# A change to a kernel

A Trainium2 kernel in raw Bass. Each change is traced through the code before it is run; then its result is given, and at the end why.

## The inputs

From the reference program:

~~~python
kernel_name = 'mk_gnn_resnorm_d2_gnn_r8_3687d6'
~~~

The reference program's inputs, by name, type and shape:

~~~text
x: float32 [12500, 64]
src: int32 [200000]
dst: int32 [200000]
edge_attr_64: float32 [200000, 64]
edge_weight: float32 [200000]
L1_gnn_WQ: float32 [64, 64]
L1_gnn_bQ: float32 [64]
L1_gnn_WK: float32 [64, 64]
L1_gnn_bK: float32 [64]
L1_gnn_WE: float32 [64, 64]
L1_gnn_bE: float32 [64]
L1_gnn_WV: float32 [64, 64]
L1_gnn_bV: float32 [64]
~~~

## The kernel

This version passes the check below. Parts that the changes do not touch are left out, as marked.

~~~python
import math
from contextlib import ExitStack
import concourse.bass as bass
from concourse import mybir
F32 = mybir.dt.float32
BF16 = mybir.dt.bfloat16
I32 = mybir.dt.int32
U32 = mybir.dt.uint32
ALU = mybir.AluOpType
ACT = mybir.ActivationFunctionType
AX = mybir.AxisListType.X
P = 128
# ... lines 13 to 17 left out
GE = GT * P
# ... lines 19 to 21 left out
NB = 10
ROUND = 12582912.0
TILES = 1568
PAIRS = TILES // 2
RUN = 8
DENSE_TILES = 1088
DENSE_COLS = 6144
SUM_TILES = 140
# ... lines 30 to 36 stand in the diff
ROWS = 6
DENSE_ITERS = 78
# ... lines 39 to 47 stand in the diff
LN_BLOCKS = 14
KVQ_BLOCKS = 7
EDGE_BUFS = 6
KV_BUFS = 4
BASE_TURNS = 24
PUT_BUFS = 3
ARENA = 30720
QUART = 32
SPAN = P // QUART + 1
class Chain:
    def __init__(self, eng, sem, base=0):
        self.eng, self.sem, self.base, self.n = eng, sem, base, 0
    def __call__(self, ins):
        self.n += 1
        ins.then_inc(self.sem, 1)
        self.eng.wait_ge(self.sem, self.base + self.n)
def general(nc, ctx, sem, x, src, dst, edge_attr, edge_weight, WQ, bQ, WK, bK, WE, bE, WV, bV, out):
    N, D = x.shape
    E = src.shape[0]
    DH = D // HEADS
    NJ = -(-N // P // (2 * NB)) * 2 * NB
# ... lines 69 to 71 left out
    NT = P * NJ
# ... lines 73 to 75 left out
    EP = NCH * CE
    NQ = EP // GE
    QB = -(-NQ // P)
# ... lines 79 to 88 left out
    edge_rows = nc.dram_tensor("edge_rows", [EP + P, D], F32).ap()
# ... lines 90 to 101 left out
    x_sb = sb("x_sb", [P, NJ * D])
    u_sb = sb("u_sb", [P, NJ * D])
# ... lines 104 to 126 left out
    ones = sb("ones", [P, NJ])
# ... lines 128 to 133 left out
    first = sb("first", [P, 1])
# ... lines 135 to 142 left out
    prev_nat, dst_f, prev_f = nat_f[:, 0].bitcast(I32), nat_f[:, 1], nat_f[:, 2]
    src_f = sums[:, :, :].rearrange("p a e -> p (a e)")[:, 0:QB * GE].rearrange("p (r i) -> p r i", i=GE)
# ... lines 145 to 148 left out
    src_hi, src_lo, dst_hi, dst_lo = (digits[:, a] for a in range(4))
    HOT = 2 * P + 3 * NJ
    HB = 4
# ... lines 152 to 190 left out
    class EdgeSems:
        def __init__(self, name, parts):
            def one(what):
                return sem(f"{what}_{name}")
            def pair(what):
                return [sem(f"{what}_{name}{b}") for b in range(2)]
# ... lines 197 to 213 left out
    S_ATT = EdgeSems("att", 1)
# ... lines 215 to 249 left out
    def run_sp(sp):
        sp.wait_ge(cleared, 1)
        for a, nat in ((src, src_nat), (dst, dst_nat), (edge_weight, w_nat)):
            full = (QB - 1) * P
            sp.dma_start(nat[:, 0:QB - 1, :], a[0:full * GE].rearrange("(r p i) -> p r i", p=P, i=GE)).then_inc(loaded_e, 16)
            sp.dma_start(nat[0:QF - full, QB - 1, :], a[full * GE:QF * GE].rearrange("(p i) -> p i", i=GE)).then_inc(loaded_e, 16)
            sp.dma_start(nat[QF - full:QF - full + 1, QB - 1, 0:REST], a[QF * GE:E].rearrange("(p i) -> p i", p=1)).then_inc(loaded_e, 16)
# ... lines 257 to 259 left out
        sp.dma_start(prev_nat[:, 1:QB - 1, :], dst[P * GE - 1:full * GE - 1].rearrange("(r p i) -> p r i", p=P, i=GE)).then_inc(loaded_e, 16)
        sp.dma_start(prev_nat[0:QF - full, QB - 1, :], dst[full * GE - 1:QF * GE - 1].rearrange("(p i) -> p i", i=GE)).then_inc(loaded_e, 16)
        sp.dma_start(prev_nat[QF - full:QF - full + 1, QB - 1, 0:REST], dst[QF * GE - 1:E - 1].rearrange("(p i) -> p i", p=1)).then_inc(loaded_e, 16)
# ... lines 263 to 270 left out
        sp.dma_start(same_rows[0:full * GE].rearrange("(r p i) -> p r i", p=P, i=GE), same_nat[:, 0:QB - 1, :]).then_inc(same_stored, 16)
        sp.dma_start(same_rows[full * GE:NQ * GE].rearrange("(p i) -> p i", i=GE), same_nat[0:NQ - full, QB - 1, :]).then_inc(same_stored, 16)
        sp.wait_ge(cleared, 2)
        for p0, p1 in ((0, 112), (112, NP)):
            sp.dma_start(x_sb[p0:p1, :], x[p0 * NJ:p1 * NJ, :].rearrange("(p j) f -> p (j f)", j=NJ)).then_inc(loaded_x, 16)
        def zero_ends(S, F):
            rows, half = edge_rows, P // 2
            end = rows.shape[0] - P
            for b in range(2):
                sp.dma_start(rows[end + b * half:end + (b + 1) * half, :], zeros[0:half, 0:D]).then_inc(S.rows_stored[b], 16)
        def load_same(S, b, at):
            rows = P if S is S_ATT else D
# ... lines 283 to 412 left out
    def run_act(act):
# ... lines 414 to 420 left out
        size = (EP + NT) * D // (4 * P)
# ... lines 422 to 495 left out
    def run_dve(dve):
        v = nc.vector
        link = Chain(dve, vec_pre)
# ... lines 499 to 512 left out
        for a, to in ((0, src_pf), (1, dst_pf), (2, w_p[:, 0:NT_TILES])):
            to_v = to.rearrange("p (q u) -> p u q", u=GT)
            for r in range(QB):
                rows = min(P, NQ - r * P)
# ... lines 517 to 730 left out
    def run_pe(pe):
# ... lines 732 to 742 left out
        for nat in (src_f, dst_f, w_nat):
            for r in range(QB):
                rows = min(P, NQ - r * P)
# ... lines 746 to 846 left out
def window_starts(E, N, top):
    runs, low = [], 0
    for s in range(0, PAIRS, RUN):
        at = (s + RUN / 2) * 2 * P / E
        slope = round(2 * N * at * 2 * P / E)
        first = round(N * at * at - P / 2 - slope * (RUN - 1) / 2)
# ... lines 853 to 859 left out
        low = first + slope * (RUN - 1) if n == RUN else top
    return runs
def pieces(lo, hi, size):
    at = lo
# ... lines 864 to 867 left out
def fast(nc, ctx, sem, run_sem, flag, flag_ready, x, src, dst, edge_attr, edge_weight, WQ, bQ, WK, bK, WE, bE, WV, bV, out):
    N, D = x.shape
# ... lines 870 to 872 left out
    NB = -(-N // P)
    NT = NB * P
    LAST = N - (NB - 1) * P
    NQ = TILES // 4
    QB = -(-NQ // P)
# ... lines 878 to 881 left out
    RUNS = window_starts(E, N, NT - P)
    BASE = [first + slope * r for _, n, first, slope in RUNS for r in range(n)]
    assert len(BASE) == PAIRS and all(a <= b <= a + P for a, b in zip(BASE, BASE[1:])) and BASE[-1] + P >= NT
    assert BASE[DENSE_TILES // 2 - 1] + P <= DENSE_COLS
    GROUPS = -(-DENSE_COLS // GROUP)
    WIDTH = [min(GROUP, DENSE_COLS - g * GROUP) for g in range(GROUPS)]
# ... lines 888 to 891 left out
    SPILL_ROWS = SPILL * P
    GROUP_NODES = [HALF if g else NT for g in range(GROUPS)]
    GROUP_ROW = [TRASH_ROWS + sum(GROUP_NODES[:g]) + g * SPILL_ROWS for g in range(GROUPS)]
    DENSE_ROWS = GROUP_ROW[-1] + GROUP_NODES[-1] + SPILL_ROWS
    FOLD_TILES = DENSE_TILES - SUM_TILES
    assert TRASH_ROWS * GROUP >= DENSE_TILES * P and sum(n for n, near in CHUNKS[:SUM_CHUNKS]) * STREAMS == SUM_TILES
    assert BASE[(SUM_TILES - 1) // 2] + P <= GROUP
    DENSE_BLOCKS = DENSE_COLS // P
# ... lines 900 to 913 left out
    x_sb = sb("x_sb", [P, NB * D])
    u_sb = sb("u_sb", [P, NB * D])
    src_idx = sb("src_idx", [P, TILES], I32)
    w_tab = sb("w_tab", [P, TILES])
    rel = sb("rel", [P, TILES])
    ident = sb("ident", [P, P])
    halves = sb("halves", [P, D])
    iota_f = sb("iota_f", [P, P])
    prior = sb("prior", [P, 2 * P])
    earlier = prior[:, P:2 * P]
    blank = sb("blank", [P, GROUP])
    ones = sb("ones", [P, P])
    spare = sb("spare", [P, STREAMS])
# ... lines 927 to 932 left out
    bad = sb("bad", [P, 7])
    bad_all = sb("bad_all", [1, 4])
# ... lines 935 to 938 left out
    arena = sb("arena", [P, ARENA])
    banks = ctx.enter_context(nc.psum_tensor("banks", [P, 8, 512], F32))
# ... lines 941 to 953 left out
    carve = Carver()
    base = carve(TILES)
    src_f = carve(TILES)
    dst_f = carve(TILES)
# ... lines 958 to 964 stand in the diff
    dst_step = carve(TILES)
    key = carve(DENSE_TILES)
    dense_idx = carve(DENSE_TILES, dt=I32)
    add_idx = carve(DENSE_TILES, dt=I32)
    add_w = carve(DENSE_TILES)
    repeats = carve(STREAMS)
    keep = carve(STREAMS, dt=I32)
# ... lines 972 to 978 stand in the diff
    quarters = carve(QUART)
    deg_sums = junk.rearrange("p s e -> p (s e)")[:, 0:4 * NB]
    same_before = carve(FOLD_TILES)
    trash = carve(FOLD_TILES)
    nth_tile = carve(FOLD_TILES)
    fold_keep = carve(STREAMS, LOAD_ROUNDS[1], dt=I32)
    fold_else = carve(STREAMS, LOAD_ROUNDS[1], dt=I32)
    spill_top = carve(8)
    spill_no = carve(8)
    spill_count = carve(2)
    spill_slot = carve(SPILL, 8)
    spill_at = carve(8, 3)
    spill_list = carve(SPILL, 3)
    spill_edge = carve(SPILL, dt=I32)
    spill_dst = carve(SPILL, dt=I32)
    spill_w = carve(SPILL)
    spill_row = carve(SPILL, 2)
# ... lines 996 to 1005 stand in the diff
    src_nf, dst_nf, key_nf = nat_f[:, 0], nat_f[:, 1], nat_f[:, 2]
    low_ni = nat_f[:, 0].bitcast(I32)
    carve = Carver()
    agg = carve(AGG)
    ring = carve(SLOTS, GROUP)
# ... lines 1011 to 1019 left out
    carve = Carver()
# ... lines 1021 to 1036 left out
    carve.at = edges_end
    x1T = carve(2, KVQ_BLOCKS * P)
    kvq = carve(2, KVQ_BLOCKS, 3 * D)
    pads_set, consts, nat_loaded, w_loaded = sem("pads_set"), sem("consts"), sem("nat_loaded"), sem("w_loaded")
# ... lines 1041 to 1047 stand in the diff
    spill_hots = sem("spill_hots")
    spill_listed = sem("spill_listed")
    spill_named = sem("spill_named")
    spill_fetched = sem("spill_fetched")
    spill_ready = sem("spill_ready")
    spill_written = sem("spill_written")
    spill_vec = sem("spill_vec")
    spill_gathered = run_sem("spill_gathered")
    planes_act = run_sem("planes_act")
    planes_dve = run_sem("planes_dve")
# ... lines 1058 to 1064 stand in the diff
    rows_loaded = [sem("rows_loaded0"), sem("rows_loaded1")]
    rows_done = sem("rows_done")
    summed = sem("summed")
    adds_ready = sem("adds_ready")
    added = [sem(f"added{s}") for s in range(STREAMS)]
# ... lines 1070 to 1142 left out
    WIN, OFF = windows(DENSE_TILES // 2, ITERS, TPI // 2)
    DONE = finished(WIN, FIRST_BLOCK)
    LOOPS = ITERS + 1
    DUE = [[] for _ in range(LOOPS)]
    DUE_UPTO = [0] * LOOPS
    for i, blocks in enumerate(DONE):
        at = i + 2 if i < ITERS - 3 else ITERS - 1 if i < ITERS - 1 else ITERS
# ... lines 1150 to 1154 left out
    A_WIN, A_OFF = windows(0, ATT, 4)
# ... lines 1156 to 1184 left out
    assert all(sum(1 for m in z if ITEMS[m][0] == "pair") <= PLANES for z in ITEMS_IN)
# ... lines 1186 to 1211 left out
        at = GROUP_ROW[g] + (GROUP_NODES[g] if kind == "spill" else 0) + j * P
        return dense_v[at:at + P, :]
    UPDATES = []
    for i in range(LOOPS):
        late = [b for b in DUE[i] if b >= DENSE_BLOCKS]
# ... lines 1217 to 1220 left out
    assert max(GROUP_AT) < LOOPS
    UPDATED_AT = {}
    for n, (kind, i, what) in enumerate(UPDATES):
        for b in (what if kind == "tail" else GROUP_BLOCKS[what]):
# ... lines 1225 to 1237 stand in the diff
    LOAD_OF = [(n, i) for n, (c, first, m) in enumerate(LOADS) for i in range(m)]
    HOT_BATCHES = TILES // HB
    ADDS_READY, ready = [], 0
    for n, (c, i, m) in enumerate(LOADS):
        ADDS_READY += [ready + 1] * m if c >= SUM_CHUNKS else [ready + 1 + z for z in range(m)]
        ready = ADDS_READY[-1]
# ... lines 1244 to 1251 stand in the diff
        at, rows = GROUP_ROW[g], GROUP_NODES[g] + SPILL_ROWS
        return sp.dma_start(dense_v[at:at + rows, c0:c1].rearrange("(j p) c -> p j c", p=P), blank[:, c0:c1].unsqueeze(1).broadcast_to([P, rows // P, c1 - c0]))
    def setup_sp(sp):
        sp.wait_ge(pads_set, 1)
        for a, nat in ((dst, dst_nat), (src, src_nat), (edge_weight, w_nat)):
            done = w_loaded if a is edge_weight else nat_loaded
            sp.dma_start(nat[:, 0:QB - 1, :], a[0:FULL * GE].rearrange("(r p i) -> p r i", p=P, i=GE)).then_inc(done, 16)
            sp.dma_start(nat[0:QF - FULL, QB - 1, :], a[FULL * GE:QF * GE].rearrange("(p i) -> p i", i=GE)).then_inc(done, 16)
# ... lines 1260 to 1269 stand in the diff
            sp.dma_start(to, of.rearrange("(p f) -> p f", p=1)).then_inc(tables, 16)
        sp.wait_ge(tail_cleared, 1)
        sp.wait_ge(rows_done, ROUNDS)
        sp.dma_start(x_sb[:, 0:(NB - 1) * D].rearrange("p (j f) -> p j f", f=D), x[0:(NB - 1) * P, :].rearrange("(j p) f -> p j f", p=P)).then_inc(x_loaded, 16)
        sp.dma_start(x_sb[0:LAST, (NB - 1) * D:NB * D], x[(NB - 1) * P:N, :]).then_inc(x_loaded, 16)
# ... lines 1275 to 1277 left out
        for a in range(8):
            sp.dma_start(e_bias[:, a, :], bE.partition_broadcast(P)).then_inc(tables, 16)
    def run_sp(sp):
# ... lines 1281 to 1301 left out
        for a in range(ATT):
# ... lines 1303 to 1316 left out
            sp.dma_start(att_buf(a)[:, 0:upto], dst[t0:t0 + upto].partition_broadcast(P)).then_inc(win_loaded[n], 16)
        n_y = 0
        for c in range(NB // LN_BLOCKS):
# ... lines 1320 to 1322 left out
            sp.dma_start(out[j0 * P:whole * P, :].rearrange("(j p) f -> p j f", p=P), u_sb[:, j0 * D:whole * D].rearrange("p (j f) -> p j f", f=D)).then_inc(y_stored, 16)
            n_y += 1
            if whole < j1:
                sp.dma_start(out[whole * P:N, :], u_sb[0:LAST, whole * D:NB * D]).then_inc(y_stored, 16)
                n_y += 1
        sp.wait_ge(y_stored, 16 * n_y)
    def setup_pool(pool):
# ... lines 1330 to 1334 left out
        pool.memset(ones[:, :], 1.0).then_inc(consts, 1)
        pool.wait_ge(consts, 1)
        pool.affine_select(out=ident[:, :], in_=ident[:, :], compare_op=ALU.not_equal, fill=1.0, base=0, pattern=[[-1, P]], channel_multiplier=1)
        pool.affine_select(out=earlier, in_=earlier, compare_op=ALU.is_gt, fill=0.0, base=0, pattern=[[-1, P]], channel_multiplier=1).then_inc(consts, 1)
        pool.iota(trash, pattern=[[P, FOLD_TILES]], base=SUM_TILES * P, channel_multiplier=1, allow_small_or_imprecise_dtypes=True)
        pool.iota(nth_tile, pattern=[[1, FOLD_TILES]], base=1, channel_multiplier=0, allow_small_or_imprecise_dtypes=True)
        pool.iota(spill_no, pattern=[[1, 8]], base=1, channel_multiplier=0, allow_small_or_imprecise_dtypes=True)
# ... lines 1342 to 1344 left out
        for at, n, first, slope in RUNS:
# ... lines 1346 to 1349 left out
        pool.wait_ge(consts, 4)
        pool.affine_select(out=halves[:, :], in_=halves[:, :], compare_op=ALU.not_equal, fill=1.0, base=-D, pattern=[[-1, D]], channel_multiplier=1).then_inc(consts, 1)
        gp = nc.gpsimd
        for r in range(ROUNDS):
# ... lines 1354 to 1363 stand in the diff
            if r == ROUNDS - FETCH_AT:
                pool.wait_ge(spill_named, 1)
                for of, to in ((src, spill_src), (dst, spill_dst), (edge_weight, spill_w)):
                    for b in range(SPILL):
                        gp.indirect_dma_start(out=to[:, b:b + 1], out_offset=None, in_=of.rearrange("(e o) -> e o", o=1),
                                             in_offset=bass.IndirectOffsetOnAxis(ap=spill_edge[:, b:b + 1].bitcast(U32), axis=0)).then_inc(spill_fetched, 16)
            pool.wait_ge(adds_ready, ADDS_READY[r])
            for s, t in enumerate(round_tiles(r)):
                if i and not folded:
                    pool.wait_ge(added[s], 16 * r)
                if not CHUNKS[c][1]:
                    gp.indirect_dma_start(out=dense, out_offset=bass.IndirectOffsetOnAxis(ap=add_idx[:, t:t + 1].bitcast(U32), axis=0),
                                         in_=add_w[:, t:t + 1], in_offset=None, compute_op=ALU.add).then_inc(added[s], 16)
                else:
                    idx = add_idx if folded else dense_idx
                    gp.indirect_dma_start(out=dense, out_offset=bass.IndirectOffsetOnAxis(ap=idx[:, t:t + 1].bitcast(U32), axis=0),
                                         in_=add_w[:, t:t + 1], in_offset=None).then_inc(added[s], 16)
# ... lines 1381 to 1404 left out
        for at, n, first, slope in RUNS:
# ... lines 1406 to 1416 left out
    def setup_act(act):
        act.wait_ge(key_made, 1)
        act.dma_start(key_rows[0:FULL * GE].rearrange("(r p i) -> p r i", p=P, i=GE), key_nf[:, 0:QB - 1, :]).then_inc(key_stored, 16)
        act.wait_ge(key_stored, 16)
        act.wait_ge(nat_copied, 12)
        def load_rows(n):
            c, i, m = LOADS[n]
            size, near = CHUNKS[c]
# ... lines 1425 to 1431 stand in the diff
        for rnd in range(ROUNDS):
# ... lines 1433 to 1440 stand in the diff
                if n >= 2:
                    act.wait_ge(hots_used, n - 1)
                for t in range(HB):
                    col = n * HB + t
                    last = nc.scalar.activation(hot_hw[:, n % 2, t, :], hot_hi[:, n % 2, t, :], ACT.Copy, scale=w_tab[:, col:col + 1])
# ... lines 1446 to 1450 left out
        act.dma_start(node_rows[0].rearrange("(j p) f -> p j f", p=P), u_sb[:, :].rearrange("p (j f) -> p j f", f=D)).then_inc(node_first, 16)
# ... lines 1452 to 1532 left out
        at = P + 8 * BASE_TURNS + a % 2 * 8 * HEADS
# ... lines 1534 to 1538 left out
    def setup_dve(dve):
        v = nc.vector
        link = Chain(dve, pre)
        for nat in (dst_nat, src_nat):
            v.memset(nat[:, QB - 1, :], 0)
        v.memset(w_nat[:, QB - 1, :], 0.0).then_inc(pads_set, 1)
# ... lines 1545 to 1548 left out
        def copy_turned(n, to):
            to_v = to.rearrange("p (q u) -> p u q", u=4)
            for r in range(QB):
                rows = min(P, NQ - r * P)
                m = n * QB + r
                dve.wait_ge(nat_turned, m + 1)
                v.tensor_copy(to_v[:, :, r * P:r * P + rows], banks[:, m % 4, :].rearrange("p (u q) -> p u q", u=4)[:, :, 0:rows]).then_inc(nat_copied, 1)
# ... lines 1556 to 1578 left out
        link(v.tensor_scalar(src_hi[:, d], src_hi[:, d], float(DENSE_ROWS - 1), None, ALU.min))
        link(v.tensor_copy(dense_idx, src_hi[:, d]))
        link(v.tensor_scalar(dense_idx, dense_idx, GROUP.bit_length() - 1, None, ALU.logical_shift_left))
        link(v.tensor_scalar(tmp_i[:, d], dst_i[:, d], GROUP - 1, None, ALU.bitwise_and))
# ... lines 1583 to 1620 stand in the diff
            link(v.tensor_scalar(tmp_i, src_idx[:, :], 7, None, ALU.logical_shift_right))
            link(v.tensor_copy(src_hi, tmp_i))
        def dst_digits():
# ... lines 1624 to 1636 stand in the diff
            dve.wait_ge(consts, 5)
            v.tensor_tensor(quarters, halves[:, 0:QUART], halves[:, QUART:2 * QUART], ALU.add).then_inc(quarters_set, 1)
        iota_ps = banks[:, 7, 0:P]
# ... lines 1640 to 1643 left out
        def hots(n):
            if n >= 2:
                dve.wait_ge(hots_used, n - 1)
            at = slice(n * HB, (n + 1) * HB)
            def is_digit(to, digit, size):
                return v.tensor_tensor(to, iota_ps[:, 0:size].unsqueeze(1).broadcast_to([P, HB, size]), digit[:, at].unsqueeze(2).broadcast_to([P, HB, size]), ALU.is_equal)
            is_digit(hot_hi[:, n % 2, :, 0:NB], src_hi, NB)
# ... lines 1651 to 1656 stand in the diff
            load, at = LOAD_OF[rnd]
            if at == 0:
# ... lines 1659 to 1665 stand in the diff
                    v.scalar_tensor_tensor(junk[:, s, 0:P], keys[:, s, e], key[:, t:t + 1], weights[:, s, e], ALU.is_equal, ALU.mult, accum_out=add_w[:, t:t + 1])
                    last = v.scalar_tensor_tensor(junk[:, s, P:2 * P], keys[:, s, e], key[:, t:t + 1], earlier_ps, ALU.is_equal, ALU.mult, accum_out=repeats[:, s:s + 1])
                last.then_inc(rows_done, 1)
                dve.wait_ge(rows_done, rnd + 1)
                vec = Chain(dve, summed, rnd * 3)
                v.tensor_scalar(keep, repeats, 0.0, -1.0, ALU.is_gt, ALU.add)
                vec(v.scalar_tensor_tensor(elsewhere, repeats, 0.0, spare[:, :], ALU.is_gt, ALU.mult))
                cols = slice(CHUNK_AT[c], CHUNK_AT[c] + size * STREAMS)
                idx = add_idx[:, cols].rearrange("p (s i) -> p s i", s=STREAMS)[:, :, i]
                vec(v.tensor_tensor(idx, dense_idx[:, cols].rearrange("p (s i) -> p s i", s=STREAMS)[:, :, i], keep, ALU.bitwise_and))
                vec(v.tensor_tensor(idx, idx, elsewhere, ALU.bitwise_or))
            elif c >= SUM_CHUNKS:
# ... lines 1678 to 1681 left out
                dve.wait_ge(rows_done, rnd + 1)
# ... lines 1683 to 1691 left out
            else:
# ... lines 1693 to 1698 left out
                dve.wait_ge(rows_done, rnd + 1)
            if rnd + 1 == ROUNDS or ADDS_READY[rnd + 1] > ADDS_READY[rnd]:
                dve.sem_inc(adds_ready, 1)
            if rnd == 0:
# ... lines 1703 to 1761 stand in the diff
        fin(v.tensor_scalar(deg[:, 1, :], banks[:, 6, P:P + NB], 1.0, None, ALU.add))
        v.tensor_scalar(inv_out[:, :], deg[:, 0, :], 0.0, None, ALU.is_gt)
        fin(v.tensor_scalar(inv_in9[:, :], deg[:, 1, :], 0.0, 1.0 - ALPHA, ALU.is_gt, ALU.mult))
# ... lines 1765 to 1779 left out
        dve.wait_ge(spill_fetched, 16 * 3 * SPILL)
# ... lines 1781 to 1784 left out
        late(v.scalar_tensor_tensor(spill_row[:, :, 1], spill_row[:, :, 1], float(HALF + SPILL_ROWS), spill_base, ALU.mult, ALU.add))
        late(v.tensor_scalar(spill_row[:, :, 1], spill_row[:, :, 1], float(DENSE_ROWS - 1), None, ALU.min))
        late(v.tensor_copy(spill_idx, spill_row[:, :, 1]))
        late(v.tensor_scalar(spill_idx, spill_idx, GROUP.bit_length() - 1, None, ALU.logical_shift_left))
# ... lines 1789 to 1796 stand in the diff
        dve.wait_ge(node_first, 16)
        v.tensor_scalar(flag[:, :], bad_all[:, 3:4], 0.0, None, ALU.is_gt).then_inc(flag_ready, 1)
    def run_dve(dve):
        v = nc.vector
        iota_ps = banks[:, 7, 0:P]
# ... lines 1802 to 1808 left out
        def add_window(k, i):
            n = k * ITERS + i
            win = banks[:, 5 + (k * LOOPS + i) % 2, :]
            first, size = WIN[i]
# ... lines 1813 to 1845 left out
        for k in range(STEPS):
            if k == STEPS - 1:
                v.memset(out_scale[:, :], 1.0)
            for i in range(LOOPS):
# ... lines 1850 to 1855 left out
                if done:
                    dve.wait_ge(turned, DUE_STAGES * k + sum(1 for z in DUE[:i + 1] if z))
                    parts = banks[:, 3 + (k * LOOPS + i) % 2, 0:256].rearrange("p (j f) -> p j f", f=D)
                    late = [b for b in done if b < DENSE_BLOCKS]
# ... lines 1860 to 1912 left out
        def picks(a):
# ... lines 1914 to 1924 left out
            v.tensor_tensor(pick[:, a % 2, :].rearrange("p (r e) -> p r e", r=4), att_buf(a).rearrange("p (r e) -> p r e", r=4), base_ps.unsqueeze(2).broadcast_to([P, 4, 2 * P]), ALU.is_equal).then_inc(pick_made, 1)
            v.tensor_tensor(put[:, a % PUT_BUFS, :, :], iota_ps.unsqueeze(1).broadcast_to([P, 8, P]), rel[:, t].unsqueeze(2).broadcast_to([P, 8, P]), ALU.is_equal).then_inc(pick_made, 1)
# ... lines 1927 to 1936 left out
        def add_messages(a):
            win = banks[:, 5 + a % 2, :]
            first, size = A_WIN[a]
# ... lines 1940 to 1980 left out
    def setup_pe(pe):
# ... lines 1982 to 1984 left out
        for nat in (dst_nf, src_nf, w_nat):
            if nat is w_nat:
                pe.wait_ge(w_loaded, 16 * 3)
            for r in range(QB):
                rows = min(P, NQ - r * P)
                if n >= 4:
                    pe.wait_ge(nat_copied, n - 3)
                for u in range(4):
# ... lines 1993 to 2012 stand in the diff
            last.then_inc(hots_used, 1)
        pe.wait_ge(quarters_set, 1)
        pe.wait_ge(deg_copied, 1)
        for r in range(4):
# ... lines 2017 to 2030 stand in the diff
        def node_ready(k, b):
            if k == 0:
                if not asked[0]:
# ... lines 2034 to 2045 left out
        def item(k, m):
# ... lines 2047 to 2064 left out
            else:
                pe.wait_ge(spill_gathered, 16 * SPILL * (k + 1))
# ... lines 2067 to 2167 left out
def build(nc, x, src, dst, edge_attr, edge_weight, WQ, bQ, WK, bK, WE, bE, WV, bV, out):
    args = (x, src, dst, edge_attr, edge_weight, WQ, bQ, WK, bK, WE, bE, WV, bV, out)
    with ExitStack() as ctx:
        def sem(name):
            return ctx.enter_context(nc.semaphore(name))
# ... lines 2173 to 2186 left out
        def _(sp):
# ... lines 2188 to 2194 left out
        def _(pool):
# ... lines 2196 to 2202 left out
        def _(act):
# ... lines 2204 to 2210 left out
        def _(dve):
# ... lines 2212 to 2218 left out
        def _(pe):
# ... lines 2220 to 2246 left out
~~~

## The check

Each version is built for the chip and then run in the instruction-level simulator with its race detector on. The run must end, and the outputs must be finite and agree with the reference within bounds. A version can fail by a data race, a semaphore race, a deadlock, NaN or inf, wrong values, a read of memory that it has not written, or a refusal by the build. The simulator fills memory that was never written with NaN and refuses most reads of bytes that still belong to an earlier tile.

## Change 1, to the kernel above

~~~diff
--- before.py
+++ after.py
@@ -30,7 +30,6 @@
 TRASH_ROWS = 136
 SPILL = 2
 GROUP = 1024
-FIRST_COLS = 128
 TPI = 6
 SLOTS = 7
 PLANES = 4
@@ -39,9 +38,10 @@
 RAW_SPAN = 0.92
 AGG = 16 * P
 STREAMS = 4
-CHUNKS = [(19, 0), (16, 2), (36, 1), (36, 1), (33, 1), (33, 1), (33, 1), (33, 1), (33, 1)]
+CHUNKS = [(19, 0), (16, 2), (36, 1), (36, 1), (36, 1), (36, 1), (33, 1), (15, 1), (14, 1), (13, 1), (11, 1), (7, 1)]
 SUM_CHUNKS = 2
-FETCH_AT = 8
+FETCH_AT = 12
+HOT_FROM = 3
 LOAD_ROUNDS = (5, 5, 3)
 HB = 8
 FAR = 17
@@ -958,7 +958,7 @@
     dst_i = carve(TILES, dt=I32)
     tmp_i = carve(TILES, dt=I32)
     ROW = max(n + 2 * near for near, n in enumerate(LOAD_ROUNDS)) * P
-    assert 2 * STREAMS * ROW <= carve.at and STREAMS * ROW + STREAMS * LOAD_ROUNDS[0] * P <= (NB - 1) * D
+    assert 2 * STREAMS * ROW <= carve.at and STREAMS * ROW <= 2 * QB * GE and 3 * QB * GE <= (NB - 1) * D
     src_lo = carve(TILES)
     src_hi = carve(TILES)
     dst_lo = carve(TILES)
@@ -972,7 +972,6 @@
     elsewhere = carve(STREAMS, dt=I32)
     junk = carve(STREAMS, 5 * P)
     hot_lo = carve(2, HB, P)
-    hot_at = carve.at
     hot_hi = carve(2, HB, NB + SPAN)
     hot_hw = carve(2, HB, NB + SPAN)
     hot_dst = carve(2, HB, QUART)
@@ -996,10 +995,10 @@
     spill_idx = carve(SPILL, dt=I32)
     spill_low = carve(SPILL, dt=I32)
     spill_base = carve(SPILL)
-    spill_hot = hot_lo.rearrange("p a t e -> p (a t e)")[:, 0:8 * P].rearrange("p (i e) -> p i e", e=P), arena[:, hot_at:hot_at + 8 * P].rearrange("p (i e) -> p i e", e=P)
-    FIRST_ROW = LOAD_ROUNDS[0] * P
-    row_at = [(u_sb, 0, ROW), (x_sb, 0, ROW)], [(arena, 0, ROW), (arena, STREAMS * ROW, ROW)], [(u_sb, STREAMS * ROW, FIRST_ROW), (x_sb, STREAMS * ROW, FIRST_ROW)]
-    rows_at = [[z[:, at:at + STREAMS * size].rearrange("p (s e) -> p s e", s=STREAMS) for z, at, size in kinds] for kinds in row_at]
+    spill_hot = [u_sb[:, at:at + 8 * P].rearrange("p (i e) -> p i e", e=P) for at in range(STREAMS * ROW, STREAMS * ROW + SPILL * 8 * P, 8 * P)]
+    assert STREAMS * ROW + SPILL * 8 * P <= NB * D
+    row_at = [(u_sb, 0), (arena, 0)], [(x_sb, 0), (arena, STREAMS * ROW)]
+    row_in = [[z[:, at:at + STREAMS * ROW].rearrange("p (s e) -> p s e", s=STREAMS) for z, at in kinds] for kinds in row_at]
     nat_i = u_sb[:, 0:3 * QB * GE].rearrange("p (a r i) -> p a r i", a=3, i=GE)
     src_nat, dst_nat, w_nat = nat_i[:, 0].bitcast(I32), nat_i[:, 1].bitcast(I32), nat_i[:, 2]
     nat_f = x_sb[:, 0:3 * QB * GE].rearrange("p (a r i) -> p a r i", a=3, i=GE)
@@ -1041,7 +1040,7 @@
     nat_floats, nat_turned, nat_copied = sem("nat_floats"), sem("nat_turned"), sem("nat_copied")
     bad_counted, bad_summed, pre, blank_set = sem("bad_counted"), sem("bad_summed"), sem("pre"), sem("blank_set")
     first_cleared = sem("first_cleared")
-    dense_cleared = [sem(f"dense_cleared{g}") for g in range(GROUPS)]
+    dense_cleared = [[sem(f"dense_cleared{g}_{h}") for h in range(2 if g else 1)] for g in range(GROUPS)]
     fold_vec = sem("fold_vec")
     spill_counted = sem("spill_counted")
     spill_based = sem("spill_based")
@@ -1058,7 +1057,7 @@
     pair_used = run_sem("pair_used")
     tables = sem("tables")
     key_made = sem("key_made")
-    digits_made = sem("digits_made")
+    checks_made = sem("checks_made")
     key_stored = sem("key_stored")
     tail_cleared = sem("tail_cleared")
     x_loaded = sem("x_loaded")
@@ -1225,13 +1224,14 @@
             UPDATED_AT[b] = n
     assert len(UPDATED_AT) == NB
     ROUNDS = DENSE_TILES // STREAMS
-    ROUND_OF = [(c, i) for c, (n, near) in enumerate(CHUNKS) for i in range(n)]
+    CHUNK_ORDER = list(range(len(CHUNKS) - 1, SUM_CHUNKS - 1, -1)) + list(range(SUM_CHUNKS))
+    ROUND_OF = [(c, i) for c in CHUNK_ORDER for i in range(CHUNKS[c][0])]
+    FOLD_ROUNDS = sum(n for n, near in CHUNKS[SUM_CHUNKS:])
     CHUNK_AT = [STREAMS * sum(n for n, near in CHUNKS[:c]) for c in range(len(CHUNKS))]
     assert len(ROUND_OF) == ROUNDS and all(n >= FAR + 2 for n, near in CHUNKS if not near)
-    LOADS = [(c, i, min(LOAD_ROUNDS[near], n - i)) for c, (n, near) in enumerate(CHUNKS) for i in range(0, n, LOAD_ROUNDS[near])]
-    row_in = [rows_at[2 if n % 2 and c == 0 else n % 2] for n, (c, i, m) in enumerate(LOADS)]
-    assert CHUNKS[0][1] == 0 and all(near for n, near in CHUNKS[1:])
-    FIRST_ARENA = min(n for n, z in enumerate(row_in) if z is rows_at[1])
+    LOADS = [(c, i, min(LOAD_ROUNDS[CHUNKS[c][1]], CHUNKS[c][0] - i)) for c in CHUNK_ORDER for i in range(0, CHUNKS[c][0], LOAD_ROUNDS[CHUNKS[c][1]])]
+    assert all(near == 1 for n, near in CHUNKS[SUM_CHUNKS:]) and STREAMS * FOLD_ROUNDS == FOLD_TILES
+    FIRST_SUM = min(n for n, (c, i, m) in enumerate(LOADS) if c < SUM_CHUNKS)
     LOADED = [0] * len(LOADS)
     for n, (c, i, m) in enumerate(LOADS):
         LOADED[n] = (16 if c >= SUM_CHUNKS else 32) + (LOADED[n - 2] if n >= 2 else 0)
@@ -1244,8 +1244,10 @@
     def round_tiles(r):
         c, i = ROUND_OF[r]
         return [CHUNK_AT[c] + s * CHUNKS[c][0] + i for s in range(STREAMS)]
+    COUNTED_AT, PLACE_AT, NAME_AT = 16, FOLD_ROUNDS + 4, FOLD_ROUNDS + 9
+    PACE = [3 if c == 0 else 2 for c, i in ROUND_OF]
     def hots_upto(rnd):
-        return max(0, rnd + 1 - CHUNKS[0][0]) * HOT_BATCHES // (ROUNDS - CHUNKS[0][0])
+        return sum(PACE[HOT_FROM:rnd + 1]) * HOT_BATCHES // sum(PACE[HOT_FROM:])
     def att_buf(a):
         return dst_end if a == ATT - 1 else dst_in[:, a % EDGE_BUFS, :]
     def clear(sp, g, c0, c1):
@@ -1260,10 +1262,13 @@
             sp.dma_start(nat[QF - FULL:QF - FULL + 1, QB - 1, 0:REST], a[QF * GE:E].rearrange("(p i) -> p i", p=1)).then_inc(done, 16)
         sp.wait_ge(blank_set, 1)
         sp.dma_start(dense_v[0:1, :], blank[0:1, :]).then_inc(first_cleared, 16)
-        clear(sp, 0, 0, FIRST_COLS).then_inc(first_cleared, 16)
-        sp.wait_ge(rows_loaded[0], 32)
-        for g in range(GROUPS):
-            clear(sp, g, 0 if g else FIRST_COLS, WIDTH[g]).then_inc(dense_cleared[g], 16)
+        clear(sp, GROUPS - 1, GROUP // 2, GROUP).then_inc(dense_cleared[GROUPS - 1][1], 16)
+        sp.wait_ge(rows_loaded[0], 16)
+        clear(sp, GROUPS - 1, 0, GROUP // 2).then_inc(dense_cleared[GROUPS - 1][0], 16)
+        for g in range(GROUPS - 2, 0, -1):
+            clear(sp, g, GROUP // 2, GROUP).then_inc(dense_cleared[g][1], 16)
+            clear(sp, g, 0, GROUP // 2).then_inc(dense_cleared[g][0], 16)
+        clear(sp, 0, 0, GROUP).then_inc(dense_cleared[0][0], 16)
         for to, of in ((w_kvq[0:D, 0:D], WK), (w_kvq[0:D, D:2 * D], WV), (w_kvq[0:D, 2 * D:3 * D], WQ)):
             sp.dma_start(to, of).then_inc(tables, 16)
         for to, of in ((w_kvq[D:D + 1, 0:D], bK), (w_kvq[D:D + 1, D:2 * D], bV), (w_kvq[D:D + 1, 2 * D:3 * D], bQ)):
@@ -1354,10 +1359,13 @@
             c, i = ROUND_OF[r]
             folded = c >= SUM_CHUNKS
             if i == 0:
-                top = BASE[(CHUNK_AT[c] + CHUNKS[c][0] * STREAMS) // 2 - 1] + P - 1
-                pool.wait_ge(first_cleared, 32)
-                for g in range(top // GROUP + 1 if top >= FIRST_COLS else 0):
-                    pool.wait_ge(dense_cleared[g], 16)
+                low = BASE[CHUNK_AT[c] // 2]
+                top = BASE[(CHUNK_AT[c] + CHUNKS[c][0] * STREAMS - 1) // 2] + P - 1
+                pool.wait_ge(first_cleared, 16)
+                for g in range(low // GROUP, top // GROUP + 1):
+                    for h, z in enumerate(dense_cleared[g]):
+                        if not g or low < g * GROUP + (h + 1) * GROUP // 2 and top >= g * GROUP + h * GROUP // 2:
+                            pool.wait_ge(z, 16)
                 if r and not folded:
                     for s in range(STREAMS):
                         pool.wait_ge(added[s], 16 * r)
@@ -1425,7 +1433,7 @@
             at = (CHUNK_AT[c] + i - near) * P
             for a, of in enumerate((key_rows,) if c >= SUM_CHUNKS else (key_rows, edge_weight)):
                 rows = of[at:at + size * STREAMS * P].rearrange("(s e) -> s e", s=STREAMS)[:, 0:(m + 2 * near) * P]
-                act.dma_start(row_in[n][a][:, :, 0:(m + 2 * near) * P], rows.partition_broadcast(P)).then_inc(rows_loaded[n % 2], 16)
+                act.dma_start(row_in[n % 2][a][:, :, 0:(m + 2 * near) * P], rows.partition_broadcast(P)).then_inc(rows_loaded[n % 2], 16)
         load_rows(0)
         load_rows(1)
         n = 0
@@ -1433,8 +1441,8 @@
             load, at = LOAD_OF[rnd]
             if at == LOADS[load][2] - 1 and load + 2 < len(LOADS):
                 act.wait_ge(rows_done, rnd + 1)
-                if load + 2 == FIRST_ARENA:
-                    act.wait_ge(digits_made, 1)
+                if load + 2 == FIRST_SUM:
+                    act.wait_ge(checks_made, 1)
                 load_rows(load + 2)
             while n < hots_upto(rnd):
                 act.wait_ge(hots_made, n + 1)
@@ -1583,38 +1591,38 @@
         link(v.tensor_tensor(dense_idx, dense_idx, tmp_i[:, d], ALU.bitwise_or))
         link(v.tensor_copy(src_hi[:, d], tmp_i[:, d]))
         link(v.scalar_tensor_tensor(key, key, float(GROUP), src_hi[:, d], ALU.mult, ALU.add))
+        z = slice(SUM_TILES, DENSE_TILES)
+        link(v.tensor_scalar(dst_lo[:, z], dst_lo[:, z], -2.0, 1.0, ALU.mult, ALU.add))
+        link(v.tensor_tensor(add_w[:, z], dst_lo[:, z], w_tab[:, z], ALU.mult))
         dve.wait_ge(consts, 3)
         half, edge = E // P, E % P
-        def signs():
-            z = slice(SUM_TILES, DENSE_TILES)
-            link(v.tensor_scalar(dst_lo[:, z], dst_lo[:, z], -2.0, 1.0, ALU.mult, ALU.add))
-            link(v.tensor_tensor(add_w[:, z], dst_lo[:, z], w_tab[:, z], ALU.mult))
         def count_outside():
             v.memset(bad[:, :], 0.0)
             link(v.tensor_tensor(rel[:, :], dst_f, base, ALU.subtract))
             v.memset(rel[:, half + 1:TILES], 0.0)
             link(v.memset(rel[edge:P, half:half + 1], 0.0))
-            link(v.tensor_scalar(src_lo, rel[:, :], 0.0, None, ALU.is_lt))
-            link(v.tensor_reduce(bad[:, 0:1], src_lo, AX, ALU.add))
+            link(v.tensor_scalar(src_f, rel[:, :], 0.0, None, ALU.is_lt))
+            link(v.tensor_reduce(bad[:, 0:1], src_f, AX, ALU.add))
         def count_beyond():
-            link(v.tensor_scalar(src_hi, rel[:, :], float(P - 1), None, ALU.is_gt))
-            link(v.tensor_reduce(bad[:, 1:2], src_hi, AX, ALU.add))
+            link(v.tensor_scalar(src_f, rel[:, :], float(P - 1), None, ALU.is_gt))
+            link(v.tensor_reduce(bad[:, 1:2], src_f, AX, ALU.add))
             v.memset(rel[:, half + 1:TILES], -1.0)
             link(v.memset(rel[edge:P, half:half + 1], -1.0))
         def count_far():
             far = DENSE_TILES - FAR
-            link(v.tensor_tensor(dst_lo[:, 0:far], dst_f[:, 0:far], dst_f[:, FAR:DENSE_TILES], ALU.is_equal))
-            link(v.tensor_reduce(bad[:, 2:3], dst_lo[:, 0:far], AX, ALU.add))
+            link(v.tensor_tensor(src_f[:, 0:far], dst_f[:, 0:far], dst_f[:, FAR:DENSE_TILES], ALU.is_equal))
+            link(v.tensor_reduce(bad[:, 2:3], src_f[:, 0:far], AX, ALU.add))
         def count_near(reach):
             first = CHUNK_AT[[near for n, near in CHUNKS].index(reach)] - reach
             size = (CHUNK_AT + [DENSE_TILES])[max(c for c, (n, near) in enumerate(CHUNKS) if near == reach) + 1] - first
-            link(v.tensor_tensor(dst_lo[:, 0:size], dst_f[:, first:first + size], dst_f[:, first + reach:first + size + reach], ALU.is_equal))
-            link(v.tensor_reduce(bad[:, 2 + reach:3 + reach], dst_lo[:, 0:size], AX, ALU.add))
+            link(v.tensor_tensor(src_f[:, 0:size], dst_f[:, first:first + size], dst_f[:, first + reach:first + size + reach], ALU.is_equal))
+            link(v.tensor_reduce(bad[:, 2 + reach:3 + reach], src_f[:, 0:size], AX, ALU.add))
         def count_negative():
-            link(v.tensor_scalar(src_lo, w_tab[:, :], 0.0, None, ALU.is_lt))
-            link(v.tensor_reduce(bad[:, 5:6], src_lo, AX, ALU.add))
+            link(v.tensor_scalar(src_f, w_tab[:, :], 0.0, None, ALU.is_lt))
+            link(v.tensor_reduce(bad[:, 5:6], src_f, AX, ALU.add))
             link(v.tensor_reduce(bad[:, 6:7], bad[:, 0:6], AX, ALU.add))
             dve.sem_inc(bad_counted, 1)
+            dve.sem_inc(checks_made, 1)
         def src_digits():
             link(v.tensor_scalar(tmp_i, src_idx[:, :], P - 1, None, ALU.bitwise_and))
             link(v.tensor_copy(src_lo, tmp_i))
@@ -1624,13 +1632,12 @@
             link(v.tensor_scalar(tmp_i, dst_i, QUART - 1, None, ALU.bitwise_and))
             link(v.tensor_copy(dst_lo, tmp_i))
             link(v.tensor_scalar(tmp_i, dst_i, QUART.bit_length() - 1, None, ALU.logical_shift_right))
-            link(v.tensor_copy(dst_f, tmp_i))
+            link(v.tensor_copy(src_f, tmp_i))
         def dst_steps():
             link(v.tensor_copy(dst_i, base))
             link(v.tensor_scalar(dst_i, dst_i, QUART.bit_length() - 1, None, ALU.logical_shift_right))
-            link(v.tensor_copy(src_f, dst_i))
-            link(v.tensor_tensor(dst_step, dst_f, src_f, ALU.subtract))
-            dve.sem_inc(digits_made, 1)
+            link(v.tensor_copy(dst_step, dst_i))
+            link(v.tensor_tensor(dst_step, src_f, dst_step, ALU.subtract))
         def read_bad():
             dve.wait_ge(bad_summed, 1)
             v.tensor_copy(bad_all[:, 0:1], banks[0:1, 6, 0:1])
@@ -1651,6 +1658,35 @@
             is_digit(hot_hi[:, n % 2, :, NB:NB + SPAN], dst_step, SPAN)
             is_digit(hot_lo[:, n % 2], src_lo, P)
             is_digit(hot_dst[:, n % 2], dst_lo, QUART).then_inc(hots_made, 1)
+        late = Chain(dve, spill_vec)
+        def count_spill():
+            late(v.scalar_tensor_tensor(nth_tile, same_before, 0.0, nth_tile, ALU.is_gt, ALU.mult))
+            v.max(spill_top, nth_tile)
+            late(v.tensor_scalar(same_before, same_before, 0.0, None, ALU.is_gt))
+            late(v.tensor_reduce(spill_count[:, 0:1], same_before, AX, ALU.add))
+            late(v.tensor_scalar(spill_count[:, 1:2], spill_count[:, 0:1], 8.0, None, ALU.is_gt))
+            dve.sem_inc(spill_counted, 1)
+        def place_spill():
+            dve.wait_ge(spill_based, 1)
+            v.tensor_scalar(bad_all[:, 1:2], banks[0:1, 6, 8:9], float(SPILL_ROWS), None, ALU.is_gt)
+            v.tensor_copy(bad_all[:, 2:3], banks[0:1, 6, 9:10])
+            v.tensor_scalar(spill_at[:, :, 2], spill_top, 0.0, None, ALU.is_gt)
+            v.tensor_scalar(spill_at[:, :, 0], spill_top, float(SUM_TILES - 1), None, ALU.add)
+            v.tensor_copy(spill_at[:, :, 1], spare[:, 0:1].broadcast_to([P, 8]))
+            late(v.tensor_tensor(spill_no, spill_no, banks[:, 6, 0:1].broadcast_to([P, 8]), ALU.add))
+            late(v.tensor_tensor(spill_no, spill_no, spill_at[:, :, 2], ALU.mult))
+            for b in range(SPILL):
+                late(v.tensor_scalar(spill_slot[:, b, :], spill_no, -1.0 - b * P, None, ALU.add))
+            late(v.tensor_reduce(bad_all[:, 3:4], bad_all[:, 0:3], AX, ALU.add))
+            for b in range(SPILL):
+                late(v.tensor_tensor(spill_hot[b], iota_ps.unsqueeze(1).broadcast_to([P, 8, P]), spill_slot[:, b, :].unsqueeze(2).broadcast_to([P, 8, P]), ALU.is_equal))
+            dve.sem_inc(spill_hots, 1)
+        def name_spill():
+            dve.wait_ge(spill_listed, 1)
+            late(v.tensor_copy(spill_list, banks[:, 6, 16:16 + 4 * SPILL].rearrange("p (b c) -> p b c", b=SPILL)[:, :, 0:3]))
+            late(v.scalar_tensor_tensor(spill_row[:, :, 0], spill_list[:, :, 0], float(P), spill_list[:, :, 1], ALU.mult, ALU.add))
+            late(v.tensor_copy(spill_edge, spill_row[:, :, 0]))
+            dve.sem_inc(spill_named, 1)
         fold = Chain(dve, fold_vec)
         made = 0
         for rnd in range(ROUNDS):
@@ -1659,7 +1695,7 @@
                 dve.wait_ge(rows_loaded[load % 2], LOADED[load])
             c, i = ROUND_OF[rnd]
             size, near = CHUNKS[c]
-            keys, weights = row_in[load]
+            keys, weights = row_in[load % 2]
             if not near:
                 e = slice(at * P, (at + 1) * P)
                 for s, t in enumerate(round_tiles(rnd)):
@@ -1703,59 +1739,37 @@
                 dve.wait_ge(key_stored, 16)
                 v.memset(x_sb[:, (NB - 1) * D:NB * D], 0.0).then_inc(tail_cleared, 1)
                 v.memset(w_e2[:, :], 0.0).then_inc(tail_cleared, 1)
+            if rnd == 0:
+                src_digits()
             if rnd == 1:
-                signs()
+                dst_digits()
             if rnd == 2:
+                dst_steps()
+            if rnd == 6:
                 count_outside()
-            if rnd == 3:
+            if rnd == 8:
                 count_beyond()
-            if rnd == 4:
+            if rnd == 10:
                 count_far()
-            if rnd == 5:
+            if rnd == 12:
                 count_near(1)
-            if rnd == 6:
+            if rnd == 14:
                 count_near(2)
-            if rnd == 7:
+            if rnd == COUNTED_AT:
                 count_negative()
-            if rnd == 8:
-                src_digits()
-            if rnd == 9:
-                dst_digits()
-            if rnd == 10:
-                dst_steps()
-            if rnd == 11:
+            if rnd == 20:
                 read_bad()
+            if rnd == FOLD_ROUNDS - 1:
+                count_spill()
+            if rnd == PLACE_AT:
+                place_spill()
+            if rnd == NAME_AT:
+                name_spill()
             for n in range(made, hots_upto(rnd)):
                 hots(n)
             made = hots_upto(rnd)
-        late = Chain(dve, spill_vec)
-        late(v.scalar_tensor_tensor(nth_tile, same_before, 0.0, nth_tile, ALU.is_gt, ALU.mult))
-        v.max(spill_top, nth_tile)
-        late(v.tensor_scalar(same_before, same_before, 0.0, None, ALU.is_gt))
-        late(v.tensor_reduce(spill_count[:, 0:1], same_before, AX, ALU.add))
-        late(v.tensor_scalar(spill_count[:, 1:2], spill_count[:, 0:1], 8.0, None, ALU.is_gt))
-        dve.sem_inc(spill_counted, 1)
         dve.wait_ge(hots_used, HOT_BATCHES)
         v.tensor_copy(deg_sums, banks[:, 5, 0:4 * NB]).then_inc(deg_copied, 1)
-        dve.wait_ge(spill_based, 1)
-        v.tensor_scalar(bad_all[:, 1:2], banks[0:1, 6, 8:9], float(SPILL_ROWS), None, ALU.is_gt)
-        v.tensor_copy(bad_all[:, 2:3], banks[0:1, 6, 9:10])
-        v.tensor_scalar(spill_at[:, :, 2], spill_top, 0.0, None, ALU.is_gt)
-        v.tensor_scalar(spill_at[:, :, 0], spill_top, float(SUM_TILES - 1), None, ALU.add)
-        v.tensor_copy(spill_at[:, :, 1], spare[:, 0:1].broadcast_to([P, 8]))
-        late(v.tensor_tensor(spill_no, spill_no, banks[:, 6, 0:1].broadcast_to([P, 8]), ALU.add))
-        late(v.tensor_tensor(spill_no, spill_no, spill_at[:, :, 2], ALU.mult))
-        for b in range(SPILL):
-            late(v.tensor_scalar(spill_slot[:, b, :], spill_no, -1.0 - b * P, None, ALU.add))
-        late(v.tensor_reduce(bad_all[:, 3:4], bad_all[:, 0:3], AX, ALU.add))
-        for b in range(SPILL):
-            late(v.tensor_tensor(spill_hot[b], iota_f[:, :].unsqueeze(1).broadcast_to([P, 8, P]), spill_slot[:, b, :].unsqueeze(2).broadcast_to([P, 8, P]), ALU.is_equal))
-        dve.sem_inc(spill_hots, 1)
-        dve.wait_ge(spill_listed, 1)
-        late(v.tensor_copy(spill_list, banks[:, 6, 16:16 + 4 * SPILL].rearrange("p (b c) -> p b c", b=SPILL)[:, :, 0:3]))
-        late(v.scalar_tensor_tensor(spill_row[:, :, 0], spill_list[:, :, 0], float(P), spill_list[:, :, 1], ALU.mult, ALU.add))
-        late(v.tensor_copy(spill_edge, spill_row[:, :, 0]))
-        dve.sem_inc(spill_named, 1)
         fin = Chain(dve, deg_vec)
         v.tensor_scalar(deg[:, 0, :], banks[:, 4, 0:NB], 1.0, None, ALU.add)
         dve.wait_ge(deg_turned, 1)
@@ -1789,8 +1803,9 @@
         late(v.tensor_tensor(spill_idx, spill_idx, spill_low, ALU.bitwise_or))
         dve.sem_inc(spill_ready, 1)
         dve.wait_ge(tables, 16 * 16)
-        for g in range(GROUPS):
-            dve.wait_ge(dense_cleared[g], 16)
+        for halves_cleared in dense_cleared:
+            for z in halves_cleared:
+                dve.wait_ge(z, 16)
         for z in added:
             dve.wait_ge(z, 16 * ROUNDS)
         dve.wait_ge(spill_written, 16 * SPILL)
@@ -1993,20 +2008,31 @@
                     last = nc.tensor.transpose(banks[:, n % 4, u * P:u * P + rows], nat[0:rows, r, u * P:(u + 1) * P], ident[0:rows, 0:rows])
                 last.then_inc(nat_turned, 1)
                 n += 1
-        pe.wait_ge(bad_counted, 1)
-        nc.tensor.matmul(banks[0:1, 6, 0:1], bad[:, 6:7], ones[:, 0:1], start=True, stop=True).then_inc(bad_summed, 1)
         mm = nc.tensor.matmul
         pe.wait_ge(consts, 5)
         mm(banks[:, 4, 0:NB], blank[:, 0:P], blank[:, 0:NB], start=True, stop=False, skip_group_check=True)
         upto = BASE[-1] // QUART + SPAN
         mm(banks[:, 5, 0:upto], blank[:, 0:P], blank[:, 0:upto], start=True, stop=False, skip_group_check=True)
         for n in range(HOT_BATCHES):
+            if n == hots_upto(COUNTED_AT):
+                pe.wait_ge(bad_counted, 1)
+                mm(banks[0:1, 6, 0:1], bad[:, 6:7], ones[:, 0:1], start=True, stop=True, skip_group_check=True).then_inc(bad_summed, 1)
+            if n == hots_upto(FOLD_ROUNDS - 1):
+                pe.wait_ge(spill_counted, 1)
+                mm(banks[:, 6, 0:1], earlier, spill_count[:, 0:1], start=True, stop=True, skip_group_check=True)
+                mm(banks[0:1, 6, 8:10], ones[:, 0:1], spill_count[:, 0:2], start=True, stop=True, skip_group_check=True).then_inc(spill_based, 1)
+            if n == hots_upto(PLACE_AT):
+                pe.wait_ge(spill_hots, 1)
+                for b in range(SPILL):
+                    for i in range(8):
+                        last = mm(banks[:, 6, 16 + 4 * b:16 + 4 * b + 3], spill_hot[b][:, i, :], spill_at[:, i, :], start=i == 0, stop=i == 7, skip_group_check=True)
+                last.then_inc(spill_listed, 1)
+            end = n == HOT_BATCHES - 1
             pe.wait_ge(hots_scaled, n + 1)
             for t in range(HB):
-                col = n * HB + t
-                s0 = BASE[col // 2] // QUART
-                end = n == HOT_BATCHES - 1
                 mm(banks[:, 4, 0:NB], hot_lo[:, n % 2, t, :], hot_hw[:, n % 2, t, 0:NB], start=False, stop=end and t == HB - 1, skip_group_check=True)
+            for t in range(HB):
+                s0 = BASE[(n * HB + t) // 2] // QUART
                 at = t % 4 * QUART
                 last = mm(banks[at:at + QUART, 5, s0:s0 + SPAN], hot_dst[:, n % 2, t, :], hot_hw[:, n % 2, t, NB:NB + SPAN],
                           start=False, stop=end, tile_position=(0, at), skip_group_check=True)
@@ -2017,14 +2043,6 @@
             last = mm(banks[r * QUART:(r + 1) * QUART, 6, P:P + NB], quarters, deg_sums.rearrange("p (b r) -> p r b", r=4)[:, r, :],
                       start=True, stop=True, tile_position=(0, r * QUART), skip_group_check=True)
         last.then_inc(deg_turned, 1)
-        pe.wait_ge(spill_counted, 1)
-        mm(banks[:, 6, 0:1], earlier, spill_count[:, 0:1], start=True, stop=True, skip_group_check=True)
-        mm(banks[0:1, 6, 8:10], ones[:, 0:1], spill_count[:, 0:2], start=True, stop=True, skip_group_check=True).then_inc(spill_based, 1)
-        pe.wait_ge(spill_hots, 1)
-        for b in range(SPILL):
-            for i in range(8):
-                last = mm(banks[:, 6, 16 + 4 * b:16 + 4 * b + 3], spill_hot[b][:, i, :], spill_at[:, i, :], start=i == 0, stop=i == 7, skip_group_check=True)
-        last.then_inc(spill_listed, 1)
     def run_pe(pe):
         mm = nc.tensor.matmul
         asked = [0]
~~~

### Trace

1. Hunks in order:
- Constants: `CHUNKS` is resplit, `FETCH_AT = 12`, `HOT_FROM = 3`.
- Asserts on `ROW`; `hot_at` removed.
- `spill_hot` moves from `hot_lo` and the arena to `u_sb`; `row_in` becomes two fixed pairs (`u_sb`, `x_sb`, two arena parts).
- `dense_cleared` becomes per-half semaphores; `digits_made` becomes `checks_made`.
- `CHUNK_ORDER` puts the fold chunks 11..2 first, then 0 and 1; `LOADS`, `ROUND_OF`, `FIRST_SUM` follow; `PACE` and the formula in `hots_upto` are new.
- SP clears halves from the top group down; Pool waits per half.
- ACT indexes `row_in[n % 2]` and waits `checks_made`.
- DVE: signs move before the rounds, checks use `src_f` as scratch, digits run in rounds 0 to 2, and the spill work moves into the rounds.
- PE: bank 6 matmuls move into the hot loop; the tile loop is split in two.

2. Counts. Chunks 0 and 1 give 19+16 = 35 rounds, or 140 tiles = `SUM_TILES`. The rest gives 36·4+33+15+14+13+11+7 = 237 rounds, or 948 tiles = 1088−140. Total 272 = `ROUNDS`. `ROUND_OF[0]` is (11, 0), `ROUND_OF[236]` is chunk 2's last round, `ROUND_OF[237]` is (0, 0), `ROUND_OF[256]` is (1, 0).

3. Loads. Fold chunks at 5 rounds a load give 2+3+3+3+3+7+8·4 = 53 loads, so `FIRST_SUM` = 53. Chunk 11 has a row of 7·128 per stream and load 0 takes (5+2)·128 of it, which just fits. `ROW` is 7·128 = 896 and `STREAMS * ROW` is 3584, at most 2·4·512 = 4096. Arena rows end at 7168. Are `base`, `src_f`, `dst_f` and `dst_i` still needed when load 53 lands there? ACT waits `checks_made`, incremented after the last check in round 16, so no shown check reads them later.

4. Digits. `dst_digits` (round 1) puts its quotient into `src_f`; `dst_steps` (round 2) turns it into `dst_step`; `count_outside` reuses `src_f` only in round 6. `dst_f` is untouched until `count_near(2)` in round 14. `src_lo`, `src_hi` and `dst_lo` are no longer scratch, so the hots from round 3 read finished digits. `add_w` for the fold tiles is written before `dst_lo` is overwritten. Closed.

5. Hot pacing. `sum(PACE[3:])` is 250·2+19·3 = 557 and `HOT_BATCHES` is 196. `hots_upto(16)` = 28·196//557 = 9; at 236 it is 468·196//557 = 164; at 241 it is 483·196//557 = 169; at 271 it is 196. Could PE stop before batch 169 while DVE waits for it? `place_spill` runs before round 241's hots and needs only `spill_based`, which PE gives at n = 164 after `spill_counted` from round 236. `spill_hots` is incremented before PE needs it at 169, and `name_spill` comes in round 246. No cycle among these.

6. PSUM bank 6. PE writes column 0 at n = 9; `read_bad` reads it in round 20. The next PE write waits `spill_counted`, which follows that read. Columns 16 and up are read in `name_spill` after `spill_listed`, and PE's next bank 6 write waits `deg_copied`. The banks that accumulate across the hot loop are 4 and 5, and the Trainium skill's PSUM page confines a `start` clear to the written bank, so these groups survive.

7. `spill_hot` covers `u_sb` columns 3584 to 5632, beyond `row_in[0][0]`, which ends at 3584. The old `w_nat` there was consumed before `nat_copied` reached 12, which ACT also awaits. DVE waits `spill_listed` before its later work. No overlap shown.

8. Clears. A chunk writes destinations `low` to `top`, and columns are the destination modulo 1024. The test picks exactly the halves that meet this range. `first_cleared` has one DMA, and the wait falls to 16 with it. The SP wait on `rows_loaded[0]` at 16 matches load 0's single fold DMA.

9. Sum rounds in the new order. Pool's `added[s]` waits use the global `r`, with one increment per round per stream, so 16·237 before chunk 0 is right. DVE's equivalent is in the unchanged `if not near:` branch:
`vec = Chain(dve, summed, rnd * 3)`
followed by three `vec(...)` calls: `elsewhere`, the `bitwise_and`, the `bitwise_or`. `Chain.__call__` does `ins.then_inc(self.sem, 1)` and then `wait_ge(self.sem, self.base + self.n)`. Does the base still equal the increments already made?

10. Old order: chunk 0 was rounds 0 to 18. Round 0 has base 0 and waits 1, 2, 3; round 1 has base 3; round 18 has base 54. Three increments a round match `rnd * 3` exactly. New order: chunk 0 is rounds 237 to 255. At round 237 the base is 711 and the first `vec` waits for `summed >= 712`.

11. Could something have lifted `summed` to 711 by then? The fold branch is partly left out, but `fold = Chain(dve, fold_vec)` is a running chain on its own semaphore. The spill chain uses `spill_vec`, and checks and digits use `pre`. In the old order chunk 0 came first with an exact base of 0, so no increment before it was counted. To rescue the new order, the unseen unchanged fold lines would have to raise `summed` exactly three times a round for 237 rounds, beside `fold_vec`. Nothing printed supports this. Chunk 1, the only other sum branch, runs after chunk 0 now. So `summed` is 1 at this wait and no other printed engine line increments it.

12. Consequence: DVE stops in round 237. `adds_ready` for the sum rounds never comes, so Pool stops; no more hots are made, so PE and ACT stop; SP waits for `rows_done` at 272. All five remain blocked.

13. Weighing: the checks, digits, half clears and bank 6 moves close on the printed lines. The `summed` base is schedule-independent: a wait for 712 with one increment made. The forecast is a hang at the first chunk 0 round, after the folds, before any output is written.

Verdict before the run: it deadlocks (chance of passing: 4 in 100).

### Result

The version deadlocked.

~~~text
DeadlockException: Deadlock detected!
simulate(): machine quiescent with 42 timeline(s) still parked — deadlock:
  core 0 I-12581: parked on SemWait { wait: SyncWait { sync_type: semaphore, id: 148, ant_name: Some("adds_ready"), wait_mode: sem_ge_imm, wait_value: Some(54), wait_reg: None }, receive_overhead_ns: 8 }
  core 0 I-36226: parked on SemWait { wait: SyncWait { sync_type: semaphore, id: 153, ant_name: Some("hots_made"), wait_mode: sem_ge_imm, wait_value: Some(165), wait_reg: None }, receive_overhead_ns: 4 }
  core 0 I-52457: parked on SemWait { wait: SyncWait { sync_type: semaphore, id: 147, ant_name: Some("summed"), wait_mode: sem_ge_imm, wait_value: Some(712), wait_reg: None }, receive_overhead_ns: 7 }
  core 0 I-79101: parked on SemWait { wait: SyncWait { sync_type: semaphore, id: 154, ant_name: Some("hots_scaled"), wait_mode: sem_ge_imm, wait_value: Some(165), wait_reg: None }, receive_overhead_ns: 29 }
[cut]
~~~

## Trying a fix

Steps 9 to 12 found this. DVE's park on `summed` at 712 is `711 + 1`, the base of round 237; `adds_ready` 54 and both waits for 165 follow from it. The repair must count only chunk 0's rounds in the base.

~~~diff
--- before.py
+++ after.py
@@ -1704,5 +1704,5 @@
                 last.then_inc(rows_done, 1)
                 dve.wait_ge(rows_done, rnd + 1)
-                vec = Chain(dve, summed, rnd * 3)
+                vec = Chain(dve, summed, (rnd - FOLD_ROUNDS) * 3)
                 v.tensor_scalar(keep, repeats, 0.0, -1.0, ALU.is_gt, ALU.add)
                 vec(v.scalar_tensor_tensor(elsewhere, repeats, 0.0, spare[:, :], ALU.is_gt, ALU.mult))
~~~

`FOLD_ROUNDS` is 237, so the bases run 0, 3, up to 54 over rounds 237 to 255, equal to the increments made. Chunk 1 follows and likely leaves `summed` alone, as its branch ends on `rows_done`. `adds_ready` and `added` already count in the new order. The remaining risk is what the hang hid: late readers of the arena columns that the sum loads overwrite, and the spill work in bank 6. Those close on the printed lines. Chance of passing: 82 in 100.

The patched version passed the check.

The run confirms the count: the new base lets the `summed` waits of rounds 237 to 255 pass. The try's "likely" for chunk 1 was a guess at left-out lines, and the pass agrees with it. The patched version was not run on a chip. The patch cures the fault and gives up no overlap and no part of the change. `i * 3` would do as well, since the printed `CHUNKS` sends chunk 0 alone through `if not near:`.

## Why change 1 failed

A chain's base must equal the increments already made on its semaphore. The rule comes from the code, from `Chain.__call__`. Before the change chunk 0 ran first, so the round index was also the number of earlier sum rounds. A chip would hang too (not run): the Trainium skill's page on debugging hangs lists unsatisfiable semaphore waits as a cause.

The trace in hindsight. The forecast of a deadlock was right, and steps 9 to 12 decided it.

Step 4, "the hots from round 3", is false: `hots_upto(3)` is 2·196//557 = 0, so the first batch is made in round 4. Its "`dst_f` is untouched until `count_near(2)`" is also false: `count_outside` reads it in round 6, and none of the shown checks writes it.

Step 3 asks about `base` and `src_f` "when load 53 lands there". Load 53 uses `row_in[1]`, arena columns 3584 to 7168. With carving from 0, those two end at 3136 and load 54 is the first to reach them.

Step 7 says that DVE waits `spill_listed` before its later work. That wait stands in `name_spill`, in round 246, and rounds 242 to 245 and the hots of round 241 come before it. The step also names only `w_nat` as the old content: `u_sb` columns 3584 to 4096 held the end of `dst_nat`.

Step 11 rested on left-out fold lines. The deadlock settles its doubt: they had not raised `summed` to the base. Its "exactly three times a round" is too strict: for a `wait_ge`, any 711 or more increments before chunk 0 would have let the first wait pass. The patched version passed, so the moves that step 13 calls closed showed no second fault.

To carry over. When a change reorders loop rounds, recompute every semaphore base derived from the round index, in unchanged lines too, against the increments made before that round in the new order.
